# A change to a kernel

A Trainium2 kernel in Tile for eight cores. Each change is traced through the code before it is run; then its result is given, and at the end why.

## The inputs

From the reference program:

~~~python
kernel_name = 'mk_recurrent_d2_jaxref_r8_7bb7ac'
~~~

The reference program's inputs, by name, type and shape, before any split over the cores:

~~~text
L0_attn_x: bfloat16 [2, 1024, 128]
L0_attn_Wqkv: bfloat16 [128, 384]
L0_attn_bqkv: bfloat16 [384]
L0_attn_Wproj: bfloat16 [128, 128]
L0_attn_bproj: bfloat16 [128]
L0_ffn_norm_gamma: bfloat16 [128]
L0_ffn_slot_norm_gamma: bfloat16 [128]
L0_ffn_slot_embeds: bfloat16 [8, 64, 128]
L0_ffn_w1: bfloat16 [8, 128, 512]
L0_ffn_b1: bfloat16 [8, 512]
L0_ffn_w2: bfloat16 [8, 512, 128]
L0_ffn_b2: bfloat16 [8, 128]
L1_attn_w_qkv: bfloat16 [384, 128]
L1_attn_b_qkv: bfloat16 [384]
L1_attn_w_out: bfloat16 [128, 128]
L1_attn_b_out: bfloat16 [128]
L1_ffn_wg: bfloat16 [128, 16]
L1_ffn_bg: bfloat16 [16]
L1_ffn_w1: bfloat16 [16, 128, 32]
L1_ffn_b1: bfloat16 [16, 32]
L1_ffn_w2: bfloat16 [16, 32, 128]
L1_ffn_b2: bfloat16 [16, 128]
L1_ffn_gamma: bfloat16 [128]
L1_ffn_beta: bfloat16 [128]
~~~

## The kernel

This version passes the check below. Parts that the changes do not touch are left out, as marked.

~~~python
import numpy as np
import ml_dtypes
from concourse import mybir
import concourse.bass as bass
F16 = mybir.dt.float16
F32 = mybir.dt.float32
BF = mybir.dt.bfloat16
AF = mybir.ActivationFunctionType
ALU = mybir.AluOpType
AX = mybir.AxisListType
SC = float(8 ** -0.5)
NEG = -1.0e30
# ... lines 13 to 16 left out
def _tables():
    T, Dh = 1024, 8
# ... lines 19 to 23 left out
    S = sin[:, (f % 8) // 2].T
# ... lines 25 to 60 left out
    R = np.zeros((32, 2, 4, 32), np.float32)
# ... lines 62 to 84 left out
class Sched:
# ... lines 86 to 88 left out
    def node(self, eng, pieces, deps=(), prio=100, grp=None, alloc=None, free=(), t0=0.0, dur=None):
        n = Node()
        if callable(pieces):
            pieces = [(dur, pieces)]
        n.eng, n.pieces, n.deps, n.alloc, n.free = eng, pieces, [d for d in deps if d is not None], alloc, tuple(free)
        n.prio, n.grp, n.t0, n.start, n.end = prio, grp, t0, None, None
        n.dur = sum(d for d, _ in pieces)
        n.idx = len(self.nodes)
        self.nodes.append(n)
        return n
    def ext(self, t0, deps=(), dur=0.0):
# ... lines 100 to 110 left out
    def run(self):
        free_at = {e: self.base.get(e, 0.0) for e in ("DVE", "ACT", "POOL", "PE")}
        mode, grp = "full", [free_at["PE"]] * 4
# ... lines 114 to 118 left out
        while todo:
# ... lines 120 to 125 left out
            for n in todo:
                t = self.ready_at(n)
                if t is not None and t <= now + 1e-9:
                    if n.alloc is None or slots[n.alloc] > 0:
                        rdy.setdefault(n.eng, []).append(n)
            def go(n, t):
                n.start, n.end = t, t + n.dur
                todo.remove(n)
                if n.alloc:
                    slots[n.alloc] -= 1
                for tag in n.free:
                    rel.append((n.end + self.CROSS, tag))
            progress = False
            for n in rdy.get("ext", []):
                go(n, max(now, n.t0))
                progress = True
            for e in ("DVE", "ACT", "POOL"):
# ... lines 143 to 148 left out
            c = rdy.get("PE", [])
            row = sorted([n for n in c if n.grp is not None], key=lambda m: (m.prio, m.idx))
            full = sorted([n for n in c if n.grp is None], key=lambda m: (m.prio, m.idx))
            if mode == "row":
                if full and (not row or full[0].prio < row[0].prio):
                    if max(grp) <= now + 1e-9:
                        mode = "full"
                        free_at["PE"] = now + 0.11
                        progress = True
                else:
                    for n in row:
                        if grp[n.grp] <= now + 1e-9 and (n.alloc is None or slots[n.alloc] > 0):
# ... lines 161 to 163 left out
            elif free_at["PE"] <= now + 1e-9:
                if full and not (row and row[0].prio < full[0].prio and row[0].prio < self.urgent):
                    n = full[0]
                    go(n, now)
                    free_at["PE"] = n.end
# ... lines 169 to 176 left out
        for n in self.nodes:
            t = n.start
            for d, f in n.pieces:
                if f is not None:
                    out.append((t, n.idx, f))
# ... lines 182 to 186 left out
def kernel(tc, ins, outs):
# ... lines 188 to 204 left out
    with es:
        cp = es.enter_context(tc.sbuf_pool(name="const", bufs=1))
        wk = es.enter_context(tc.sbuf_pool(name="work", bufs=1))
        pp = es.enter_context(tc.sbuf_pool(name="pp", bufs=10))
        ps = es.enter_context(tc.psum_pool(name="ps", bufs=1))
        es.enter_context(tc.manual_schedule(engines={ET.PE, ET.DVE, ET.Activation}))
        def psB(shape, dt=F32, name="pB"):
            return ps.tile(shape, dt, name=name, tag="S", bufs=3)
        def psT(shape, dt=F32, name="pT"):
            return ps.tile(shape, dt, name=name, tag="T", bufs=4)
        def psM(shape, dt=F32, name="pM"):
            return ps.tile(shape, dt, name=name, tag="T", bufs=4)
        x = ins["L0_attn_x"]
# ... lines 218 to 224 stand in the diff
        nc.scalar.dma_start(out=b0[:], in_=ins["L0_attn_bqkv"][:].unsqueeze(0))
        se = cp.tile([128, 4, 128], BF, name="se")
        nc.scalar.dma_start(out=se[:], in_=ins["L0_ffn_slot_embeds"][:, :, :].rearrange("(c e) s d -> (e s) c d", e=2))
        pc = cp.tile([128, 112], F32, name="pc")
        nc.sync.dma_start(out=pc[:], in_=d_pc[bass.ds(j * 128, 128), :])
        cs = cp.tile([128, 512], F32, name="cs")
        nc.sync.dma_start(out=cs[:], in_=d_cs[bass.ds(j * 128, 128), :])
# ... lines 232 to 241 left out
        nc.sync.dma_start(out=w1s[:], in_=ins["L0_ffn_w1"][bass.ds(j * 2, 2), :, :].rearrange("e d h -> d e h"))
        b1r = cp.tile([1, 2, 512], BF, name="b1r")
        nc.sync.dma_start(out=b1r[:], in_=ins["L0_ffn_b1"][bass.ds(j * 2, 2), :].unsqueeze(0))
        w2s = cp.tile([128, 2, 4, 128], BF, name="w2s")
        nc.sync.dma_start(out=w2s[:], in_=ins["L0_ffn_w2"][bass.ds(j * 2, 2), :, :].rearrange("e (c p) d -> p e c d", p=128))
        b2r = cp.tile([1, 2, 128], BF, name="b2r")
        nc.sync.dma_start(out=b2r[:], in_=ins["L0_ffn_b2"][bass.ds(j * 2, 2), :].unsqueeze(0))
# ... lines 249 to 260 left out
        fw1 = cp.tile([128, 16, 32], BF, name="fw1")
        nc.sync.dma_start(out=fw1[:], in_=ins["L1_ffn_w1"][:, :, :].rearrange("e d f -> d e f"))
# ... lines 263 to 275 left out
        nhalf = cp.tile([128, 8], F32, name="nhalf")
        nc.vector.memset(nhalf[:], -0.5)
        one4 = cp.tile([128, 8], F32, name="one4")
        nc.vector.memset(one4[:], 1.0)
# ... lines 280 to 287 left out
        warm = cp.tile([128, 8], F32, name="warm")
        nc.gpsimd.tensor_tensor(out=warm[:, 0:2], in0=one4[:, 0:2], in1=nhalf[:, 0:2], op=ALU.pow)
        nc.scalar.activation(warm[:, 4:6], one4[:, 0:2], AF.Exp)
# ... lines 291 to 311 left out
        def qkv_bias(br, brs, name):
            q = QKV()
            q.name, q.br, q.brs = name, br, brs
            q.pK = psB([128, 2, 256], name="pK" + name)
            q.pQ = psT([128, 2, 256], name="pQ" + name)
            q.pV = psB([128, 2, 128], name="pV" + name)
# ... lines 318 to 322 left out
            q.send = wk.tile([128, 2, 272], F16, name="send" + name)
            q.va = q.send[:, :, 128:272].rearrange("p t (h n) -> p t h n", n=9)
            nc.gpsimd.memset(q.va[:, :, :, 8:9], 1.0)
            return q
        def qkv_mm(q, xT, W, Ws):
            for (pt, o) in ((q.pK, 128), (q.pQ, 0)):
                nc.tensor.matmul(pt[:, 0, :], lhsT=W[:, o:o + 128], rhs=xT[:], start=False, stop=False)
                nc.tensor.matmul(pt[:, 1, :], lhsT=Ws[:, o:o + 128], rhs=xT[:], start=False, stop=True)
                if o:
                    for t in range(2):
                        nc.tensor.matmul(q.pV[:, t, :], lhsT=xT[:, t * 128:t * 128 + 128], rhs=W[:, 256:384], start=False, stop=(t == 1))
        def v_evac(q):
            nc.scalar.activation(q.va[:, :, :, 0:8], q.pV[:].rearrange("p t (h n) -> p t h n", n=8), AF.Copy)
# ... lines 336 to 342 left out
        def q_alloc(q):
            q.Qr = wk.tile([128, 2, 128], F16, name="Qr" + q.name)
            q.Qx = wk.tile([128, 2, 4, 128], F16, name="Qx" + q.name)
            q.Qd = wk.tile([128, 3, 4, 128], F16, name="Qd" + q.name)
            q.Ks = [wk.tile([128, 9, 128], F16, name=f"Ks{s}{q.name}") for s in range(2)]
# ... lines 348 to 357 left out
        def k_own(q, s):
            a, c = sc(s)
            nc.scalar.activation(q.Ks[s][:, 0:2, :], q.send[:, :, 0:128], AF.Identity, scale=a, bias=c)
        class KV:
# ... lines 362 to 366 left out
            def kx(self, s, eng):
                a, c = sc(s)
                eng.tensor_scalar(out=self.q.Ks[s][:, 2:6, :], in0=self.rv[:, bass.ds(b * 4, 4), 0, 0:128], scalar1=a, scalar2=c, op0=ALU.mult, op1=ALU.add)
            def kd(self, s):
# ... lines 371 to 376 left out
            def vd(self, d):
                for t in range(2):
                        nc.gpsimd.tensor_scalar(out=self.q.Vd[:, d, t:t + 1, :], in0=self.srcs[d][:, :, 128:272], scalar1=pc[:, 72 + 2 * d + t:73 + 2 * d + t], scalar2=None, op0=ALU.mult)
            def vs(self):
# ... lines 381 to 383 left out
        class Attn:
# ... lines 385 to 406 left out
            def s_unit(self, S, kind, g, i, deps, prio):
# ... lines 408 to 428 left out
                f = S.node("PE", self.fills(psB, h, mm), deps=deps, prio=prio, grp=i, alloc="S")
                return S.node("DVE", red, deps=[f], prio=prio, free=["S"], dur=0.6 if n == 4 else 0.465)
            def combine(self, S, g, i0, ni, deps, prio):
                s, hh = g // 2, g % 2
                def c1():
                    mt = wk.tile([128, 2, 9 * ni], F32, name="mt" + self.name, tag=f"mt{ni}", bufs=2)
                    nc.vector.tensor_tensor(out=mt[:], in0=self.Ms[s][:, hh, i0:i0 + ni].rearrange("p i c -> p (i c)").unsqueeze(1).to_broadcast([128, 2, 9 * ni]),
                                            in1=pc[:, 0:72].rearrange("p (t c) -> p t c", t=2)[:, :, 0:9 * ni], op=ALU.add)
# ... lines 437 to 439 left out
                n1 = S.node("DVE", c1, deps=deps, prio=prio, dur=0.35)
                h = {}
                r = slice(32 * i0, 32 * (i0 + ni))
                def c2():
                    pm = psT([128, 2, 128], name="pm")
# ... lines 445 to 448 left out
                n2 = S.node("PE", c2, deps=[n1], prio=prio, alloc="T", dur=0.45)
                n3 = S.node("ACT", lambda: nc.scalar.activation(self.Qa[r, :, g, :], h["pm"][r], AF.Copy), deps=[n2], prio=prio, free=["T"], dur=0.265)
                def c4():
                    for d in range(3):
                        nc.gpsimd.tensor_copy(self.Qad[r, d:d + 1, g, :], self.Qa[r, bass.ds(u_of(d), 1), g, :])
                n4 = S.node("POOL", c4, deps=[n3], prio=prio, dur=0.75)
                return n3, n4
            def t_unit(self, S, kind, g, i, deps, prio, pvdeps):
# ... lines 457 to 462 left out
                if kind == "X":
                    mm = [(c128(c), Ks[rows(i), 2 + c, :], Qa[rows(i), 1, g, :], 0.107) for c in range(4)]
                    pvs = [(128 * c, 2 + c, 4 * i + g) for c in range(4)]
                elif kind == "Y":
# ... lines 467 to 469 left out
                    pvs = [(128 * c, sl, 4 * i + g) for c, sl in enumerate((0, 1, 6, 7))]
                else:
                    w = 256
                    mm = [(lambda bk: bk[:, 0:256], Ks[rows(i), 8, :], Qad[rows(i), 2, 2 * s:2 * s + 2, :], 0.214)]
                    pvs = [(128 * h2, 8, 4 * i + 2 * s + h2) for h2 in range(2)]
                h = {}
                def ex():
                    h["P"] = pp.tile([128, 512], F16, name="P")
                    nc.scalar.activation(h["P"][:, 0:w], h["bank"][:, 0:w], AF.Exp, scale=SC)
                def pv():
                    O, P = self.O, h["P"]
                    for col, slot, hd in pvs:
                        if slot >= 6:
                            nc.tensor.matmul(O[:, :, hd, :], lhsT=P[:, col:col + 128], rhs=q.Vd[:, slot - 6, :, 9 * hd:9 * hd + 9], start=False, stop=False)
                        else:
                            v = q.send[:, slot, 128 + 9 * hd:137 + 9 * hd] if slot < 2 else q.Vs[:, slot - 2, 9 * hd:9 * hd + 9]
                            nc.tensor.matmul(O[:, 0 if slot == 0 else 1, hd, :], lhsT=P[:, col:col + 128], rhs=v, start=False, stop=False)
                tag = "T"
                f = S.node("PE", self.fills(psT, h, mm), deps=deps, prio=prio, grp=i, alloc="T")
                early = (g, i // 2, kind) in self.early
                x = S.node("ACT", ex, deps=[f] + ([] if early else self.tdeps), prio=prio, free=["T"], alloc="P", dur=0.48 if w == 512 else 0.265)
                if early:
                    self.exps.append(x)
                return S.node("PE", pv, deps=[x] + pvdeps, prio=prio + 400, free=["P"], dur=0.03 * len(pvs))
            early = ()
            def build(self, S, qx, kown, kx, kd, qd, vs, vd, tdeps):
                self.tdeps, self.exps = tdeps, []
                W, pvs, zd = {}, [], {}
                pr = 100
                for s in range(2):
                    for i in range(4):
                        W[(s, i)] = self.s_unit(S, "W", 2 * s, i, [qx, kown[s]], 100 + i if s == 0 else 190 + i)
                pr = 110
                for g in range(4):
                    s = g // 2
                    for i0, ni in (((0, 2), (2, 2)) if g in (0, 3) else ((0, 4),)):
                        rs = [self.s_unit(S, "X", g, i0 + k, [qx, kx[s]], pr + 5 * k) for k in range(ni)]
                        rs += [self.s_unit(S, "E", g, i0 + k, [qd, kd[s]], pr + 10 + 5 * k) for k in range(ni)]
                        na, nd = self.combine(S, g, i0, ni, rs + [W[(s, i0 + k)] for k in range(ni)], pr + 11)
                        pr += 10 * ni
                        tp = 400 + pr
                        for k in range(ni):
                            pvs.append(self.t_unit(S, "X", g, i0 + k, [na, kx[s]], tp + k, [vs]))
                        for k in range(ni):
                            pvs.append(self.t_unit(S, "Y", g, i0 + k, [na, nd, kown[s], kd[s]], tp + 4 + k, vd[:2]))
                        for k in range(ni):
                            if g % 2 == 0:
                                zd[(s, i0 + k)] = nd
                            else:
                                pvs.append(self.t_unit(S, "Z", g, i0 + k, [nd, zd[(s, i0 + k)], kd[s]], tp + 8 + k, vd[2:]))
                return pvs
# ... lines 521 to 523 left out
        def attn_out(O, Wp, bp, name):
            rl = wk.tile([128, 2, 16], F32, name="rl" + name)
            nc.vector.reciprocal(out=rl[:], in_=O[:, :, :, 8])
            on = wk.tile([128, 2, 16, 8], F16, name="on" + name)
            nc.vector.tensor_tensor(out=on[:].rearrange("p t h n -> p (t h) n"), in0=O[:, :, :, 0:8].rearrange("p t h n -> p (t h) n"),
                                    in1=rl[:].rearrange("p t h -> p (t h)").unsqueeze(2).to_broadcast([128, 32, 8]), op=ALU.mult)
            pt = psB([128, 2, 128], F16, name="pot")
            pso = psB([128, 2, 128], name="pso")
            for t in range(2):
                nc.tensor.matmul(pso[:, t, :], lhsT=ones_bf[:, 0:128], rhs=bp[:], start=(t == 0), stop=False)
            for t in range(2):
# ... lines 535 to 541 stand in the diff
        def bn(src, name):
            st = wk.tile([128, 2, 6], F32, name="st" + name)
            mv = wk.tile([128, 2, 2], F32, name="mv" + name)
            for t in range(2):
                nc.vector.bn_stats(out=st[:, t, :], in_=src[:, t, :])
            for t in range(2):
                nc.vector.bn_aggr(out=mv[:, t, :], in_=st[:, t, :])
# ... lines 549 to 558 stand in the diff
                nc.vector.tensor_scalar(out=dst[:, t, :], in0=src[:, t, :], scalar1=mv[:, t, 0:1], scalar2=rs[:, t:t + 1],
                                        op0=ALU.subtract, op1=ALU.mult)
        W1 = cp.tile([128, 512], BF, name="W1")
        W1s = cp.tile([128, 256], BF, name="W1s")
        b1qs = cp.tile([1, 256], BF, name="b1qs")
        wg32 = cp.tile([128, 16], F32, name="wg32")
        bg32 = cp.tile([1, 16], F32, name="bg32")
        fb132 = cp.tile([128, 4], F32, name="fb132")
        gbh = cp.tile([128, 2, 128], F32, name="gbh")
        def f_w1a():
            pw = psT([128, 4, 128], BF, name="pw")
# ... lines 570 to 575 left out
        def f_w1b():
# ... lines 577 to 580 left out
            nc.gpsimd.tensor_copy(fb132[:], fb1[:])
            nc.gpsimd.tensor_scalar(out=gbh[:], in0=gb[:], scalar1=0.5, scalar2=None, op0=ALU.mult)
        recv0 = wk.tile([128, 16, 272], F16, name="recv0")
# ... lines 584 to 586 left out
        sq = wk.tile([128, 128], F32, name="sq")
        for c in range(4):
            nc.scalar.activation(sq[:], se[:, c, :], AF.Square, accum_out=ss[:, c:c + 1])
        mv0 = bn(x_own, "0")
        ve4 = wk.tile([128, 2, 2], F32, name="ve4")
# ... lines 592 to 599 stand in the diff
        swap_w(b0s[:], b0[:, 0:256], nc.vector)
        q0 = qkv_bias(b0, b0s, "0")
        at0 = Attn(q0)
        xh = wk.tile([128, 2, 128], F16, name="xh")
        normalize(xh, x_own, mv0, rs4[:, 0, :])
        nbz = wk.tile([128, 2], F32, name="nbz")
        nc.vector.scalar_tensor_tensor(out=nbz[:], in0=mv0[:, :, 0], scalar=-1.0, in1=rs4[:, 1, :], op0=ALU.mult, op1=ALU.mult)
        z = wk.tile([128, 2, 128], F16, name="z")
        for t in range(2):
            nc.scalar.activation(z[:, t, :], x_own[:, t, :], AF.Identity, scale=rs4[:, 1, t:t + 1], bias=nbz[:, t:t + 1])
        pxt = psM([128, 2, 128], F16, name="pxt")
        for t in range(2):
            nc.tensor.transpose(pxt[:, t, :], xh[:, t, :], I16[:])
        xT = wk.tile([128, 256], F16, name="xT")
        nc.vector.tensor_copy(xT[:], pxt[:].rearrange("p t k -> p (t k)"))
# ... lines 615 to 632 stand in the diff
            cc.wait_inc(sd, 16, acquire=[zr[:]])
        gg = wk.tile([128, 2], F32, name="gg")
        nc.vector.tensor_copy(gg[:], gcol[:])
        gp = wk.tile([128, 1], F32, name="gp")
        nc.vector.scalar_tensor_tensor(out=gp[:], in0=gg[:, 0:1], scalar=float(128 ** 0.5), in1=gg[:, 1:2], op0=ALU.mult, op1=ALU.mult)
# ... lines 638 to 658 left out
        def qkv_nodes(S, q, kv, t_kv, first=0):
            qr = S.node("DVE", lambda: q_rope(q), prio=1, dur=1.1)
            qx = S.node("DVE", lambda: q_mask(q), deps=[qr], prio=2, dur=0.8)
            qd = S.node("POOL", lambda: q_dyn(q), deps=[qx], prio=2, dur=1.65)
            kown = [None] * first + [S.node("ACT", (lambda s=s: k_own(q, s)), prio=3 + s, dur=0.5) for s in range(first, 2)]
            ar = S.ext(t_kv)
            kx = [S.node("DVE", lambda: kv.kx(0, nc.vector), deps=[ar], prio=5, dur=0.33),
                  S.node("POOL", lambda: kv.kx(1, nc.gpsimd), deps=[ar], prio=40, dur=1.5)]
            kd = [S.node("ACT", lambda: kv.kd(0), deps=[ar], prio=6, dur=1.2),
                  S.node("POOL", lambda: kv.kd(1), deps=[ar], prio=41, dur=1.5)]
            vs = S.node("POOL", kv.vs, deps=[ar], prio=119, dur=0.65)
            vd = [S.node("POOL", (lambda d=d: kv.vd(d)), deps=[ar], prio=125, dur=1.25) for d in range(3)]
            return qx, kown, kx, kd, qd, vs, vd
        S = Sched({"S": 3, "T": 4, "P": 10}, {"ACT": 0.0, "DVE": 0.3})
        S.urgent = 0
        kv0 = KV(q0, recv0)
        h = {}
        q_alloc(q0)
        ops0 = qkv_nodes(S, q0, kv0, 5.4)
# ... lines 678 to 680 left out
        def n_psn():
            h["psn"] = psT([128, 4, 128], F16, name="psn")
# ... lines 683 to 685 left out
        x2_ = S.node("PE", n_psn, deps=[x1_], prio=0, alloc="T", dur=0.43)
        nsn = S.node("ACT", lambda: nc.scalar.activation(snT[:], h["psn"][:].rearrange("p c k -> p (c k)"), AF.Copy, scale=gp[:]), deps=[x2_], prio=0, free=["T"], dur=0.57)
        nso = S.node("POOL", lambda: nc.gpsimd.tensor_copy(snTo[:], snT[:, bass.ds(j * 128, 128)]), deps=[nsn], prio=0, dur=0.24)
        w1_ = S.node("PE", f_w1a, deps=[], prio=60, alloc="T", dur=0.43, t0=3.0)
        w2_ = S.node("ACT", f_w1a2, deps=[w1_], prio=60, free=["T"], dur=0.5)
        S.node("POOL", f_w1b, deps=[w2_], prio=900, dur=3.0, t0=14.0)
        cexp, cts = [], []
        for t in range(2):
            def n_pcb(t=t):
                h["pcb", t] = psT([128, 512], name="pcb")
# ... lines 696 to 699 left out
            def n_cexp(t=t):
                nc.scalar.activation(Cb[:, t, :], h["pcb", t][:], AF.Exp, bias=h["nm", t][:], accum_out=csum[:, t:t + 1])
            def n_pct(t=t):
                h["pct", t] = psT([128, 4, 128], F16, name="pct")
                for c in range(4):
                    nc.tensor.transpose(h["pct", t][:, c, :], Cb[:, t, 128 * c:128 * c + 128], I16[:])
            a1 = S.node("PE", n_pcb, deps=[nsn], prio=10 + t, alloc="T", dur=0.43)
            a2 = S.node("DVE", n_nm, deps=[a1], prio=10 + t, dur=0.6)
            a3 = S.node("ACT", n_cexp, deps=[a2], prio=10 + t, free=["T"], dur=0.67)
            a4 = S.node("PE", n_pct, deps=[a3], prio=30 + t, alloc="T", dur=0.43)
            a5 = S.node("ACT", (lambda t=t: nc.scalar.activation(CT[:, t], h["pct", t][:], AF.Copy)), deps=[a4], prio=30 + t, free=["T"], dur=0.48)
            cexp.append(a3)
            cts.append(a5)
        azt, az = S.ext(3.1), S.ext(7.0)
        dm, de = [], []
        for k in range(2):
            def n_pl(k=k):
                h["pl", k] = psT([128, 512], name="pl")
                nc.tensor.matmul(h["pl", k][:].rearrange("p (r c) -> p r c", r=2), lhsT=snTo[:], rhs=zTr[:, bass.ds(b * 4 + 2 * k, 2), :], start=True, stop=True)
            a1 = S.node("PE", n_pl, deps=[nso, azt], prio=0, alloc="T", dur=0.43)
            dm.append(S.node("DVE", (lambda k=k: nc.vector.tensor_reduce(out=mx2[:, k:k + 1], in_=h["pl", k][:], op=ALU.max, axis=AX.X)), deps=[a1], prio=0, dur=0.6))
        dn = S.node("DVE", lambda: nc.vector.tensor_reduce(out=nmx[:], in_=mx2[:], op=ALU.max, axis=AX.X, negate=True), deps=dm, prio=0, dur=0.08)
        for k in range(2):
            de.append(S.node("ACT", (lambda k=k: nc.scalar.activation(DT[:, 512 * k:512 * k + 512], h["pl", k][:], AF.Exp, bias=nmx[:], accum_out=dsum[:, k:k + 1])), deps=[dn], prio=0, free=["T"], dur=0.67))
        def n_pd():
            h["pd"] = psT([128, 8, 128], F16, name="pd")
            for c in range(8):
                nc.tensor.transpose(h["pd"][:, c, :], DT[:, 128 * c:128 * c + 128], I16[:])
        def n_rds():
            nc.vector.tensor_reduce(out=rds[:], in_=dsum[:], op=ALU.add, axis=AX.X)
            nc.vector.reciprocal(out=rds[:], in_=rds[:])
        def n_psl():
            h["psl"] = psT([128, 128], name="psl")
            for n in range(8):
                nc.tensor.matmul(h["psl"][:], lhsT=Dm[:, n, :], rhs=zr[:, bass.ds(b * 4 + n // 2, 1), n % 2, :], start=(n == 0), stop=(n == 7))
        def n_pst():
            h["pst"] = psT([128, 128], F16, name="pst")
            nc.tensor.transpose(h["pst"][:], slo[:], I16[:])
        def n_ph():
            ph = h["ph"] = psT([128, 8, 64], name="ph")
# ... lines 740 to 747 left out
        def n_peo():
            h["peo"] = psT([128, 128], name="peo")
# ... lines 750 to 754 left out
        def n_eog():
            with tc.collective(replica_groups=RG, shared_outs=[eor[:]], sems=1) as cc:
                (s_,) = cc.sems
                cc.remote_dma_broadcast_einops(eor[:], eo[:], remote_sem=s_, repeat="R p c -> S p R c")
                cc.wait_inc(s_, 16, acquire=[eor[:]])
        c1 = S.node("PE", n_pd, deps=de, prio=0, alloc="T", dur=0.86)
        c2 = S.node("ACT", lambda: nc.scalar.activation(Dm[:], h["pd"][:], AF.Copy), deps=[c1], prio=0, free=["T"], dur=0.91)
        c2b = S.node("DVE", n_rds, deps=de, prio=0, dur=0.3)
        c3 = S.node("PE", n_psl, deps=[c2, az], prio=0, alloc="T", dur=0.86)
        c4 = S.node("ACT", lambda: nc.scalar.activation(slo[:], h["psl"][:], AF.Copy, scale=rds[:]), deps=[c3, c2b], prio=0, free=["T"], dur=0.25)
        c5 = S.node("PE", n_pst, deps=[c4], prio=0, alloc="T", dur=0.11)
        c6 = S.node("ACT", lambda: nc.scalar.activation(slT[:], h["pst"][:], AF.Copy, scale=gg[:, 0:1]), deps=[c5], prio=0, free=["T"], dur=0.25)
        gl = S.node("ACT", lambda: nc.scalar.activation(warm[:, 6:8], one4[:, 0:2], AF.Gelu), deps=de + cexp + [c6], prio=0, dur=1.4)
        EARLY = [(0, 0, "X"), (0, 0, "Y")]
        c7 = S.node("PE", n_ph, deps=[c6], prio=0, alloc="T", dur=1.0)
        c8 = S.node("ACT", lambda: nc.scalar.activation(hT[:], h["ph"][:], AF.Gelu), deps=[c7, gl], prio=0, free=["T"], dur=0.48)
        el = S.node("ACT", lambda: nc.scalar.activation(warm[:, 6:8], one4[:, 0:2], AF.Exp), deps=[c8], prio=0, dur=1.4)
        c9 = S.node("PE", n_peo, deps=[c8], prio=20, alloc="T", dur=0.7)
        c10 = S.node("ACT", lambda: nc.scalar.activation(eo[:], h["peo"][:], AF.Copy), deps=[c9], prio=20, free=["T"], dur=0.2)
# ... lines 774 to 778 left out
        def n_pf():
            pf = h["pf"] = psT([128, 2, 128], name="pf")
            for t in range(2):
                for c in range(4):
                    nc.tensor.matmul(pf[:, t, :], lhsT=CT[:, t, c, :], rhs=eor[:, bass.ds(b * 4 + c, 1), :], start=(c == 0), stop=(c == 3))
# ... lines 784 to 789 left out
        d1 = S.node("DVE", n_hrs, deps=cexp, prio=390, dur=0.3)
        d2 = S.node("PE", n_pf, deps=cts + [aeo], prio=390, alloc="T", dur=0.9)
        d3 = S.node("ACT", n_th, deps=[d2, d1, el], prio=390, dur=0.52)
        d4 = S.node("DVE", n_u0, deps=[d3], prio=390, free=["T"], dur=0.53)
        S.node("DVE", lambda: nc.vector.scalar_tensor_tensor(out=g0[:], in0=th0[:], scalar=1.0, in1=u0[:], op0=ALU.add, op1=ALU.mult), deps=[d3, d4], prio=390, dur=0.35)
        qx, kown, kx, kd, qd, vs, vd = ops0
        at0.early = EARLY
        at0.build(S, qx, kown, kx, kd, qd, vs, vd, [el])
# ... lines 798 to 804 left out
        nc.vector.tensor_tensor(out=x1[:], in0=sg[:], in1=x_own[:], op=ALU.add)
        px1p = psT([128, 2, 128], name="px1p")
# ... lines 807 to 811 left out
        def pair(ap):
            return ap.rearrange("p k (t q) -> p t q k", t=2)
        q1 = qkv_bias(b1q, b1qs, "1")
        at1 = Attn(q1)
# ... lines 816 to 821 left out
        px1 = psM([128, 2, 128], F16, name="px1")
        for t in range(2):
            nc.tensor.transpose(px1[:, t, :], xh16[:, t, :], I16[:])
        xT1 = wk.tile([128, 256], F16, name="xT1")
        nc.vector.tensor_copy(xT1[:], px1[:].rearrange("p t k -> p (t k)"))
# ... lines 827 to 846 stand in the diff
            cc.wait_inc(s1_, 16, acquire=[recv1[:]])
        R = {}
        v = wk.tile([128, 10, 16], F32, name="v")
        vsub = wk.tile([128, 8, 4], F32, name="vsub")
        vR = wk.tile([128, 2, 512], F32, name="vR")
# ... lines 852 to 855 left out
        for _ in range(9):
            STEP.append(float(np.float32(STEP[-1] / 33.0)))
# ... lines 858 to 863 left out
        sel = wk.tile([128, 2, 16], F16, name="sel")
        hs = wk.tile([128, 2, 4, 128], F16, name="hs")
        selT = wk.tile([16, 2, 128], F16, name="selT")
        uz = wk.tile([128, 2, 128], F32, name="uz")
        tz = wk.tile([128, 2, 128], F32, name="tz")
# ... lines 869 to 875 stand in the diff
        qx, kown, kx, kd, qd, vs, vd = qkv_nodes(S, q1, kv1, 4.1, 1)
        RP = 90
        t8 = wk.tile([128, 2, 8], F32, name="t8")
        nl = wk.tile([128, 2], F32, name="nl")
        ee = wk.tile([128, 2, 16], F32, name="ee")
# ... lines 881 to 883 left out
        def r_prt():
            prt = h["prt"] = psT([128, 2, 16], name="prt")
# ... lines 886 to 896 left out
        def r_ee():
            for t in range(2):
                nc.scalar.activation(ee[:, t, :], h["prt"][:, t, :], AF.Exp, bias=nl[:, t:t + 1], accum_out=esum[:, t:t + 1])
# ... lines 900 to 903 left out
        def r_rg():
            with tc.collective(replica_groups=RG, shared_outs=[rrecv[:]], sems=1) as cc:
                (s2_,) = cc.sems
                cc.remote_dma_broadcast_einops(rrecv[:], mm[:].rearrange("p t e -> p (t e)"), remote_sem=s2_, repeat="R p c -> S p R c")
                cc.wait_inc(s2_, 16, acquire=[rrecv[:]])
        def r_v():
            mo = rrecv[:, bass.ds(b * 4, 4), :]
            nc.vector.scalar_tensor_tensor(out=den[:], in0=rrecv[:, bass.ds(4 - b * 4, 4), :], scalar=1e-6, in1=mo, op0=ALU.add, op1=ALU.add)
            e4 = bass.ds(j * 4, 4)
            nc.vector.reciprocal(out=vsub[:], in_=den[:].rearrange("p r (t e) -> p (r t) e", t=2)[:, :, e4])
            ro = rrecv[:].rearrange("p r (t e) -> p (r t) e", t=2)
            nc.vector.tensor_tensor(out=vsub[:], in0=ro[:, bass.ds(b * 8, 8), e4], in1=vsub[:], op=ALU.mult)
        def r_vf():
            nc.vector.reciprocal(out=den[:], in_=den[:])
            nc.vector.tensor_tensor(out=vf, in0=rrecv[:, bass.ds(b * 4, 4), :], in1=den[:], op=ALU.mult)
        def r_rep(q):
# ... lines 920 to 928 stand in the diff
        ar = S.ext(0.0, deps=[n], dur=3.0)
        nv = S.node("DVE", r_v, deps=[ar], prio=RP, dur=0.8)
        nvf = S.node("DVE", r_vf, deps=[nv], prio=230, dur=1.1)
        nrep = [S.node("POOL", (lambda q=q: r_rep(q)), deps=[nv], prio=1, dur=0.55) for q in range(2)]
        nown = S.node("POOL", r_own, deps=[nvf], prio=3, dur=0.2)
        vr_ = []
        for q in range(2):
            def r_t(q=q):
                h["pvr", q] = psT([128, 4, 128], F32, name="pvr")
                for c in range(4):
                    nc.tensor.transpose(h["pvr", q][:, c, :], vrep[:, 4 * q + c].rearrange("p e k -> p (e k)"), I32[:])
            n = S.node("PE", r_t, deps=[nrep[q]], prio=RP, alloc="T", dur=0.95)
            vr_.append(S.node("ACT", (lambda q=q: nc.scalar.activation(vR[:, q, :], h["pvr", q][:].rearrange("p c k -> p (c k)"), AF.Copy)), deps=[n], prio=RP, free=["T"], dur=0.48))
        R["thr"] = wk.tile([128, 1], F32, name="thr0")
        R["lo"] = wk.tile([128, 1], F32, name="lo")
        def r_init():
            nc.vector.memset(R["lo"][:], 0.0)
            nc.vector.tensor_scalar(out=R["thr"][:], in0=pc[:, 104:105], scalar1=STEP[1], scalar2=None, op0=ALU.mult)
        nthr = S.node("DVE", r_init, prio=RP, dur=0.1)
        nlo = nthr
        for it in range(NP):
            st, st2 = STEP[it + 1], STEP[it + 2]
            def r_ca(it=it):
                h["ca"] = wk.tile([128, 1], F32, name=f"ca{it}")
                nc.scalar.activation(junkA[:], vR[:, 1, :], AF.Sign, scale=-1.0, bias=R["thr"][:], accum_out=h["ca"][:])
            def r_cb(it=it):
                h["cb"] = wk.tile([128, 1], F32, name=f"cb{it}")
                nc.vector.tensor_scalar(out=junk[:], in0=vR[:, 0, :], scalar1=R["thr"][:], scalar2=-255.75, op0=ALU.is_ge, op1=ALU.add, accum_out=h["cb"][:])
            def r_sg(it=it):
                h["sg"] = wk.tile([128, 1], F32, name=f"sg{it}")
                nc.scalar.activation(h["sg"][:], h["ca"][:], AF.Sign, scale=-0.5, bias=h["cb"][:])
            def r_pn(it=it):
                h["pn"] = psT([128, 1], name="pn")
                nc.tensor.matmul(h["pn"][:], lhsT=gsum[:, 0:128], rhs=h["sg"][:], start=True, stop=True)
            def r_e(it=it, st=st, st2=st2):
                h["l4"] = wk.tile([128, 1], F32, name=f"l4{it}")
                nc.vector.tensor_scalar(out=h["l4"][:], in0=R["lo"][:], scalar1=16 * st, scalar2=None, op0=ALU.add)
                h["e"] = wk.tile([128, 1], F32, name=f"e{it}")
                nc.vector.scalar_tensor_tensor(out=h["e"][:], in0=pc[:, 104:105], scalar=st2, in1=h["l4"][:], op0=ALU.mult, op1=ALU.add)
            def r_nt(it=it, st=st):
                R["thr"] = wk.tile([128, 1], F32, name=f"thr{it + 1}")
                nc.scalar.activation(R["thr"][:], h["pn"][:], AF.Identity, scale=0.5 * st, bias=h["e"][:])
            def r_lo(it=it, st=st):
                R["lo"] = wk.tile([128, 1], F32, name=f"lo{it}")
                nc.vector.scalar_tensor_tensor(out=R["lo"][:], in0=h["pn"][:], scalar=0.5 * st, in1=h["l4"][:], op0=ALU.mult, op1=ALU.add)
            a2 = S.node("ACT", r_ca, deps=[nthr, vr_[1]], prio=RP, dur=0.71)
            a3 = S.node("DVE", r_cb, deps=[nthr, vr_[0]], prio=RP, dur=0.66)
            a1 = S.node("DVE", r_e, deps=[nlo, a3], prio=RP, dur=0.27)
            a4 = S.node("ACT", r_sg, deps=[a2, a3], prio=RP, dur=0.2)
            a5 = S.node("PE", r_pn, deps=[a4], prio=RP, alloc="T", dur=0.15)
            if it + 1 < NP:
                nthr = S.node("ACT", r_nt, deps=[a5, a1], prio=RP, dur=0.2)
            nlo = S.node("DVE", r_lo, deps=[a5, a1] + ([nthr] if it + 1 < NP else []), prio=RP, free=["T"], dur=0.08)
        prev = nlo
        def r_dd():
            lo, step = R["lo"], STEP[NP]
# ... lines 985 to 988 left out
            nc.vector.tensor_scalar(out=lh[:, 1:2], in0=lo[:], scalar1=gt[:, 0:1], scalar2=1e-30, op0=ALU.add, op1=ALU.max)
# ... lines 990 to 993 left out
            R["dd"] = dd
        def r_pth():
            h["pth"] = psT([128, 8], name="pth")
            nc.tensor.matmul(h["pth"][:], lhsT=ones32[:], rhs=R["dd"][:].rearrange("p q e -> p (q e)"), start=True, stop=True)
        def r_tg():
            with tc.collective(replica_groups=RG, shared_outs=[trecv[:]], sems=1) as cc:
                (s3_,) = cc.sems
                cc.remote_dma_broadcast_einops(trecv[:], tsh[:], remote_sem=s3_, repeat="R p c -> S p R c")
                cc.wait_inc(s3_, 16, acquire=[trecv[:]])
        def r_cls():
            nc.vector.tensor_copy(th[:].rearrange("p q (r e) -> p r q e", r=4), trecv[:, bass.ds(b * 4, 4), :].rearrange("p r (q e) -> p r q e", q=2))
# ... lines 1005 to 1007 left out
        def r_pu():
            pu = h["pu"] = psT([128, 2, 16], name="pu")
# ... lines 1010 to 1015 left out
        def r_sel():
            nc.vector.scalar_tensor_tensor(out=sel[:], in0=h["pu"][:], scalar=512.0, in1=c2[:, 8:10, :], op0=ALU.is_lt, op1=ALU.mult)
            nc.vector.tensor_tensor(out=sel[:], in0=sel[:], in1=ge[:, 1, 8:10, :], op=ALU.add)
        def r_pst2():
            h["pst2"] = psT([16, 2, 128], F16, name="pst2")
            for tt in range(2):
                nc.tensor.transpose(h["pst2"][:, tt, :], sel[:, tt, :], I16[:])
        n = S.node("DVE", r_dd, deps=[prev], prio=RP, dur=0.5)
        n = S.node("PE", r_pth, deps=[n], prio=RP, alloc="T", dur=0.15)
        n = S.node("ACT", lambda: nc.scalar.activation(tsh[:], h["pth"][:], AF.Copy), deps=[n], prio=RP, free=["T"], dur=0.2)
        n = S.node("POOL", r_tg, deps=[n], prio=0, dur=0.1)
        n = S.ext(0.0, deps=[n], dur=3.0)
        ncl = S.node("DVE", r_cls, deps=[n, nown], prio=RP, dur=0.9)
        n = S.node("PE", r_pu, deps=[ncl], prio=RP, alloc="T", dur=0.9)
        nsel = S.node("DVE", r_sel, deps=[n], prio=RP, free=["T"], dur=0.25)
        n = S.node("PE", r_pst2, deps=[nsel], prio=RP, alloc="T", dur=0.22)
        nst = S.node("ACT", lambda: nc.scalar.activation(pair(selT[:]), h["pst2"][:].rearrange("p t (q k) -> p t q k", k=2), AF.Copy), deps=[n], prio=RP, free=["T"], dur=0.26)
        nh = []
        for t in range(2):
            def r_pse(t=t):
                h["pse", t] = psT([128, 4, 128], F32, name="pse")
                for c in range(4):
                    nc.tensor.matmul(h["pse", t][:, c, :], lhsT=ex[:, c, :], rhs=selT[:, t, :], start=(c == 0), stop=(c == 3))
            n = S.node("PE", r_pse, deps=[nst], prio=RP, alloc="T", dur=0.43)
            nh.append(S.node("DVE", (lambda t=t: nc.vector.tensor_tensor(out=hs[:, t], in0=h["pse", t][:], in1=hT1[:, :, t, :], op=ALU.mult)), deps=[n], prio=RP, free=["T"], dur=0.6))
        def r_pfo0():
            pfo = h["pfo"] = psT([128, 2, 128], name="pfo")
# ... lines 1043 to 1045 left out
        def r_pfo():
            pfo = h["pfo"]
            for k in range(2):
                nc.tensor.matmul(pfo[:, k, :], lhsT=selT[:, k, :], rhs=fb2[:], start=False, stop=False)
                for c in range(4):
# ... lines 1051 to 1061 stand in the diff
        def r_gb():
            for t in range(2):
# ... lines 1064 to 1076 stand in the diff
        def o_rl():
            O = at1.O
            nc.vector.reciprocal(out=rl[:], in_=O[:, :, :, 8])
            nc.vector.tensor_tensor(out=on[:].rearrange("p t h n -> p (t h) n"), in0=O[:, :, :, 0:8].rearrange("p t h n -> p (t h) n"),
                                    in1=rl[:].rearrange("p t h -> p (t h)").unsqueeze(2).to_broadcast([128, 32, 8]), op=ALU.mult)
        def o_pt():
            h["pot"] = psB([128, 2, 128], F16, name="pot")
            for t in range(2):
                nc.tensor.transpose(h["pot"][:, t, :], on[:, t].rearrange("p h n -> p (h n)"), I16[:])
        def o_pso():
            pso = h["pso"] = psB([128, 2, 128], name="pso")
# ... lines 1088 to 1091 left out
        n = S.node("PE", at1.finish, deps=pvs, prio=380, dur=0.2)
        n = S.node("DVE", o_rl, deps=[n], prio=380, dur=0.7)
        n = S.node("PE", o_pt, deps=[n], prio=380, alloc="S", dur=0.22)
        n = S.node("ACT", lambda: nc.scalar.activation(pair(oT[:]), h["pot"][:].rearrange("p t (q k) -> p t q k", k=2), AF.Copy), deps=[n], prio=380, dur=0.27)
        S.node("PE", o_pso, deps=[n], prio=380, dur=0.45)
# ... lines 1097 to 1100 left out
        nc.vector.tensor_tensor(out=yo[:], in0=sg1[:], in1=x1p[:], op=ALU.add)
        yr = wk.tile([128, 8, 2, 128], BF, name="yr")
        with tc.collective(replica_groups=RG, shared_outs=[yr[:]], sems=1) as cc:
            (s_,) = cc.sems
            cc.remote_dma_broadcast_einops(yr[:], yo[:], remote_sem=s_, repeat="R p t c -> S p R t c")
            cc.wait_inc(s_, 16, acquire=[yr[:]])
# ... lines 1107 to 1110 left out
~~~

## The check

Each version is built for the chip and then run in the instruction-level simulator with its race detector on. The run must end, and the outputs must be finite and agree with the reference within bounds. A version can fail by a data race, a semaphore race, a deadlock, NaN or inf, wrong values, a read of memory that it has not written, or a refusal by the build. The simulator fills memory that was never written with NaN and refuses most reads of bytes that still belong to an earlier tile. Tile gives a tile its slot at its first write; tiles of one tag take their slots in the order in which the code first writes them, while other ready work may be reordered; a deadlock over slots is found when the kernel is built.

## Change 1, to the kernel above

~~~diff
--- before.py
+++ after.py
@@ -218,7 +218,7 @@
         xf = x[:, :, :].rearrange("b t d -> (b t) d")
         x_own = cp.tile([128, 2, 128], BF, name="x_own")
         nc.sync.dma_start(out=x_own[:, 0, :], in_=xf[bass.ds(b * 1024 + j * 128, 128), :])
-        nc.sync.dma_start(out=x_own[:, 1, :], in_=xf[bass.ds(b * 1024 + 896 - j * 128, 128), :])
+        nc.scalar.dma_start(out=x_own[:, 1, :], in_=xf[bass.ds(b * 1024 + 896 - j * 128, 128), :])
         W0 = cp.tile([128, 384], BF, name="W0")
         nc.scalar.dma_start(out=W0[:], in_=ins["L0_attn_Wqkv"][:, :])
         b0 = cp.tile([1, 384], BF, name="b0")
@@ -535,7 +535,6 @@
                 nc.tensor.transpose(pt[:, t, :], on[:, t].rearrange("p h n -> p (h n)"), I16[:])
             oT = wk.tile([128, 2, 128], F16, name="oT" + name)
             nc.scalar.activation(oT[:], pt[:], AF.Copy)
-            nc.scalar.activation(warm[:, 6:8], one4[:, 0:2], AF.Gelu)
             for t in range(2):
                 nc.tensor.matmul(pso[:, t, :], lhsT=oT[:, t, :], rhs=Wp, start=False, stop=(t == 1))
             return pso
@@ -549,10 +548,8 @@
             return mv
         def layer_norm_stats(src, name):
             mv = bn(src, name)
-            ve = wk.tile([128, 2], F32, name="ve" + name)
-            nc.vector.tensor_scalar(out=ve[:], in0=mv[:, :, 1], scalar1=1e-5, scalar2=None, op0=ALU.add)
             rs = wk.tile([128, 2], F32, name="rs" + name)
-            nc.gpsimd.tensor_tensor(out=rs[:], in0=ve[:], in1=nhalf[:, 0:2], op=ALU.pow)
+            nc.gpsimd.tensor_scalar(out=rs[:], in0=mv[:, :, 1], scalar1=1e-5, scalar2=-0.5, op0=ALU.add, op1=ALU.pow)
             return mv, rs
         def normalize(dst, src, mv, rs):
             for t in range(2):
@@ -592,8 +589,8 @@
         nc.vector.tensor_scalar(out=ve4[:, 0, :], in0=mv0[:, :, 1], scalar1=1e-5, scalar2=None, op0=ALU.add)
         nc.vector.scalar_tensor_tensor(out=ve4[:, 1, :], in0=ve4[:, 0, :], scalar=1e-24 / 128, in1=mv0[:, :, 1], op0=ALU.mult, op1=ALU.max)
         rs4 = wk.tile([128, 2, 2], F32, name="rs4")
-        for a in range(2):
-            nc.gpsimd.tensor_tensor(out=rs4[:, a, :], in0=ve4[:, a, :], in1=nhalf[:, 0:2], op=ALU.pow)
+        nc.gpsimd.tensor_scalar(out=rs4[:, 0, :], in0=mv0[:, :, 1], scalar1=1e-5, scalar2=-0.5, op0=ALU.add, op1=ALU.pow)
+        nc.gpsimd.tensor_tensor(out=rs4[:, 1, :], in0=ve4[:, 1, :], in1=nhalf[:, 0:2], op=ALU.pow)
         W0s = cp.tile([128, 256], BF, name="W0s")
         swap_w(W0s[:], W0[:, 0:256], nc.vector)
         b0s = cp.tile([1, 256], BF, name="b0s")
@@ -615,18 +612,18 @@
         nc.vector.tensor_scalar(out=ss[:], in0=ss[:], scalar1=1e-24, scalar2=None, op0=ALU.max)
         sr = wk.tile([128, 4], F32, name="sr")
         nc.gpsimd.tensor_tensor(out=sr[:], in0=ss[:], in1=nhalf[:, 0:4], op=ALU.pow)
-        pzt = psB([128, 2, 128], F16, name="pzt")
+        qkv_mm(q0, xT, W0, W0s)
+        v_evac(q0)
+        pzt = psT([128, 2, 128], F16, name="pzt")
         for t in range(2):
             nc.tensor.transpose(pzt[:, t, :], z[:, t, :], I16[:])
         zT = wk.tile([128, 256], F16, name="zT")
         nc.scalar.activation(zT[:], pzt[:].rearrange("p t k -> p (t k)"), AF.Copy)
-        qkv_mm(q0, xT, W0, W0s)
-        v_evac(q0)
         rope(q0.pK, q0.send[:, :, 0:128], "k0")
         with tc.collective(replica_groups=RG, shared_outs=[zTr[:], recv0[:], zr[:]], sems=3) as cc:
             sa, sb, sd = cc.sems
+            cc.remote_dma_broadcast_einops(recv0[:], q0.send[:], remote_sem=sb, repeat="R p t c -> S p (R t) c")
             cc.remote_dma_broadcast_einops(zTr[:], zT[:], remote_sem=sa, repeat="R p c -> S p R c")
-            cc.remote_dma_broadcast_einops(recv0[:], q0.send[:], remote_sem=sb, repeat="R p t c -> S p (R t) c")
             cc.remote_dma_broadcast_einops(zr[:], z[:], remote_sem=sd, repeat="R p t c -> S p R t c")
             cc.wait_inc(sa, 16, acquire=[zTr[:]])
             cc.wait_inc(sb, 16, acquire=[recv0[:]])
@@ -827,20 +824,15 @@
         qkv_mm(q1, xT1, W1, W1s)
         v_evac(q1)
         hT1 = wk.tile([128, 4, 2, 128], F16, name="hT1")
-        for c in range(4):
-            pf1 = psT([128, 256], name="pf1")
-            nc.tensor.matmul(pf1[:], lhsT=fw1[:, 4 * c:4 * c + 4, :].rearrange("p e f -> p (e f)"), rhs=xT1[:], start=True, stop=True)
-            nc.scalar.activation(pair(hT1[:, c]), pf1[:].rearrange("p (t q k) -> p t q k", t=2, k=2), AF.Gelu, bias=fb132[:, c:c + 1])
         rope(q1.pK, q1.send[:, :, 0:128], "k1")
         normalize(xh1, x1, mv1, rs1)
         px32 = psT([128, 2, 128], F32, name="px32")
         for t in range(2):
             nc.tensor.transpose(px32[:, t, :], xh1[:, t, :], I32[:])
+        q_alloc(q1)
+        k_own(q1, 0)
         xT32 = wk.tile([128, 256], F32, name="xT32")
         nc.scalar.activation(xT32[:], px32[:].rearrange("p t k -> p (t k)"), AF.Copy)
-        q_alloc(q1)
-        k_own(q1, 0)
-        nc.scalar.activation(warm[:, 6:8], one4[:, 0:2], AF.Exp)
         with tc.collective(replica_groups=RG, shared_outs=[recv1[:]], sems=1) as cc:
             (s1_,) = cc.sems
             cc.remote_dma_broadcast_einops(recv1[:], q1.send[:], remote_sem=s1_, repeat="R p t c -> S p (R t) c")
@@ -869,7 +861,7 @@
         g1 = wk.tile([128, 2, 128], F32, name="g1")
         den = wk.tile([128, 4, 32], F32, name="den")
         vf = v[:, 0:8].rearrange("p (r t) e -> p r (t e)", t=2)
-        S = Sched({"S": 3, "T": 4, "P": 10}, {"ACT": 2.7, "PE": 0.8})
+        S = Sched({"S": 3, "T": 4, "P": 10}, {"ACT": 1.1, "PE": 0.6})
         S.urgent = 0
         kv1 = KV(q1, recv1)
         h = {}
@@ -920,9 +912,22 @@
             nc.gpsimd.tensor_copy(vrep[:, 4 * q:4 * q + 4], vsub[:, 4 * q:4 * q + 4].unsqueeze(3).to_broadcast([128, 4, 4, 32]))
         def r_own():
             nc.gpsimd.tensor_copy(v[:, 8:10].rearrange("p t e -> p (t e)").unsqueeze(1), vf[:, bass.ds(j, 1), :])
-        n = S.node("PE", r_prt, prio=0, alloc="T", dur=0.8)
+        n = S.node("PE", r_prt, t0=1.1, prio=0, alloc="T", dur=0.8)
         nlg = S.node("DVE", r_lg, deps=[n], prio=0, dur=0.4)
         nee = S.node("ACT", r_ee, deps=[nlg], prio=0, dur=0.6)
+        gx = S.node("ACT", lambda: nc.scalar.activation(warm[:, 6:8], one4[:, 0:2], AF.Gelu), deps=[nee], prio=7, dur=1.4)
+        gs = []
+        for q in range(2):
+            def r_pf1(q=q):
+                h["pf1", q] = psT([128, 2, 256], name="pf1")
+                for c in range(2):
+                    nc.tensor.matmul(h["pf1", q][:, c, :], lhsT=fw1[:, 8 * q + 4 * c:8 * q + 4 * c + 4, :].rearrange("p e f -> p (e f)"), rhs=xT1[:], start=(c == 0), stop=(c == 1))
+            def r_gelu(q=q):
+                for c in range(2):
+                    nc.scalar.activation(pair(hT1[:, 2 * q + c]), h["pf1", q][:, c, :].rearrange("p (t q k) -> p t q k", t=2, k=2), AF.Gelu, bias=fb132[:, 2 * q + c:2 * q + c + 1])
+            n1 = S.node("PE", r_pf1, prio=105, alloc="T", dur=0.43)
+            gs.append(S.node("ACT", r_gelu, deps=[n1, gx], prio=7, free=["T"], dur=0.72))
+        el1 = S.node("ACT", lambda: nc.scalar.activation(warm[:, 6:8], one4[:, 0:2], AF.Exp), deps=gs, prio=7, dur=1.4)
         nmk = S.node("DVE", r_mk, deps=[nlg], prio=0, dur=0.27)
         n = S.node("DVE", r_mm, deps=[nee, nmk], prio=0, free=["T"], dur=0.3)
         n = S.node("POOL", r_rg, deps=[n], prio=0, dur=0.1)
@@ -1051,11 +1056,9 @@
                     nc.tensor.matmul(pfo[:, k, :], lhsT=hs[:, k, c, :], rhs=fw2[:, c, :], start=False, stop=(c == 3 and k == 1))
         def r_z1():
             R["mvz"] = bn(h["pfo"], "z")
-            R["vez"] = wk.tile([128, 2], F32, name="vez")
-            nc.vector.tensor_scalar(out=R["vez"][:], in0=R["mvz"][:, :, 1], scalar1=1e-5, scalar2=None, op0=ALU.add)
         def r_pow():
             R["rsz"] = wk.tile([128, 2], F32, name="rsz")
-            nc.gpsimd.tensor_tensor(out=R["rsz"][:], in0=R["vez"][:], in1=nhalf[:, 0:2], op=ALU.pow)
+            nc.gpsimd.tensor_scalar(out=R["rsz"][:], in0=R["mvz"][:, :, 1], scalar1=1e-5, scalar2=-0.5, op0=ALU.add, op1=ALU.pow)
         def r_ga():
             for t in range(2):
                 nc.vector.scalar_tensor_tensor(out=uz[:, t, :], in0=h["pfo"][:, t, :], scalar=R["mvz"][:, t, 0:1], in1=gbh[:, 0, :], op0=ALU.subtract, op1=ALU.mult)
@@ -1064,13 +1067,13 @@
                 nc.vector.scalar_tensor_tensor(out=uz[:, t, :], in0=uz[:, t, :], scalar=R["rsz"][:, t:t + 1], in1=gbh[:, 1, :], op0=ALU.mult, op1=ALU.add)
         n0 = S.node("PE", r_pfo0, deps=[nst], prio=RP, alloc="T", dur=0.4)
         n = S.node("PE", r_pfo, deps=nh + [nst, n0], prio=RP, dur=1.1)
-        nz = S.node("DVE", r_z1, deps=[n], prio=RP, dur=0.9)
+        nz = S.node("DVE", r_z1, deps=[n], prio=RP, dur=0.7)
         n = S.node("POOL", r_pow, deps=[nz], prio=0, dur=0.67)
         n2 = S.node("DVE", r_ga, deps=[nz], prio=RP, free=["T"], dur=0.45)
         nu = S.node("DVE", r_gb, deps=[n, n2], prio=RP, dur=0.45)
         nt = S.node("ACT", lambda: nc.scalar.activation(tz[:], uz[:], AF.Tanh), deps=[nu], prio=RP, dur=0.27)
         S.node("DVE", lambda: nc.vector.scalar_tensor_tensor(out=g1[:], in0=tz[:], scalar=1.0, in1=uz[:], op0=ALU.add, op1=ALU.mult), deps=[nt], prio=RP, dur=0.33)
-        pvs = at1.build(S, qx, kown, kx, kd, qd, vs, vd, [])
+        pvs = at1.build(S, qx, kown, kx, kd, qd, vs, vd, [el1])
         rl = wk.tile([128, 2, 16], F32, name="rl1")
         on = wk.tile([128, 2, 16, 8], F16, name="on1")
         oT = wk.tile([128, 2, 128], F16, name="oT1")
~~~

### Trace

1. The hunks in order.
 - `x_own[:, 1, :]` is loaded from the scalar queue instead of sync.
 - `attn_out` loses a Gelu into `warm[:, 6:8]`.
 - `layer_norm_stats` replaces `ve` plus a tensor_tensor pow with one `nc.gpsimd.tensor_scalar` (add, pow).
 - `rs4` row 0 gets the same form; row 1 keeps the tensor_tensor.
 - `qkv_mm`/`v_evac` move ahead of `pzt`, and `pzt` goes from tag S to tag T; the `recv0` broadcast is issued before `zTr`.
 - Layer 1 loses its four inline `pf1` matmul/Gelu pairs and its Exp warmer; `q_alloc`/`k_own` move before `xT32`.
 - The second Sched gets new base times.
 - `r_prt` gets `t0=1.1`; new nodes `gx`, two `r_pf1`/`r_gelu` pairs and `el1` appear.
 - `r_z1`/`r_pow` lose `vez`.
 - `nz` gets a shorter duration, and build receives `[el1]`.

2. The load of `x_own`. The halves are `[:, 0, :]` and `[:, 1, :]`, disjoint bytes. Source rows are unchanged: for j = 0 they begin at 896. The first reader, `bn(x_own, "0")`, touches both halves, and Tile orders it after both transfers. The scalar queue is a hardware-descriptor issuer, which the Trainium skill's DMA page allows for plain copies.

3. The removed Gelu and Exp warmers. Both wrote `warm[:, 6:8]`, and no printed line reads `warm`. Could a wrong activation table be left active? The ScalarE page states that a compiler pass puts a load before each activation needing one, so warmers only shift the time of a load.

4. The new pow form. `mv` is F32 `[128, 2, 2]`; `mv[:, :, 1]` is `[128, 2]` with a step of 8 bytes, in SBUF, so GpSimd may read it. The output `rs` or `rs4[:, 0, :]` is `[128, 2]`. Scalars are immediates: (var + 1e-5)^-0.5, the old value. GpSimd already runs pow in tensor_tensor and two-op tensor_scalar (`kx` with `nc.gpsimd`), both F32 arithmetic. Is a dropped tile still read? `ve` was local. `ve4[:, 0, :]` is still written and feeds `ve4[:, 1, :]`, which the row 1 pow reads. Both rows of `rs4` are written before `normalize`, `nbz` and `z`.

5. `vez` in the tail. `r_pow` now reads `R["mvz"]`, set in `r_z1`; node `r_pow` depends on `nz`, so the closure runs after that name exists. `r_gb` reads `rsz` with deps `[n, n2]`, n being `r_pow`. This closes.

6. The layer 0 reorder. `qkv_mm(q0, xT, ...)` needs `xT`, written above by VectorE, and the bias groups opened in `qkv_bias`. Nothing it needs came from `pzt`. `pzt` is F16 `[128, 2, 128]`, 512 bytes in one bank. Tag T writes before it are `pQ0` and `pxt`; `pzt` is third of four slots, so it fits without any release. A 2-byte transpose clears its bank's bits, yet that bank is not shared with `pQ0`, since each live tile has its own bank. `zT` is read by ScalarE before the scheduled nodes are emitted.

 Does T run dry in the first Sched while `pQ0` is live? `q_rope` is on VectorE at prio 1, ready at base 0.3, and depends on nothing; its release does not wait on a T allocation. `zT`'s copy and `xT`'s copy precede, so those slots come back too.

7. The swapped broadcasts. `recv0` uses `sb`, `zTr` uses `sa`, `zr` uses `sd`; each semaphore has its own wait of 16. `q0.send` is complete in program order before the collective: column 8 by memset, V by `v_evac`, K by `rope`. Swapping issue order lets no increment meet another's wait.

8. Layer 1 `k_own(q1, 0)` ahead of `xT32`. `q_alloc` defines `Ks` just before. `k_own` reads `q1.send[:, :, 0:128]`, written by `rope` earlier. On ScalarE it waits for VectorE's `rope`; VectorE then goes to `normalize`, which waits on neither. No cycle. `qkv_nodes(..., 1)` leaves `kown[0] = None`, and `node` filters None deps.

9. The new `pf1` arithmetic. The tile is F32 `[128, 2, 256]`: 2048 bytes, exactly one bank. Trips: q=0,c=0 reads experts 0:4; q=0,c=1 reads 4:8; q=1,c=1 reads 12:16. Destinations `2 * q + c` are 0, 1, 3, matching the old `4 * c` chunks, and the bias column matches. The first matmul has start, the second does not: by the PSUM page the first clears the whole bank's bits, so the second overwrites its clear columns 256:512. Input `[128, 2, 64, 2]` agrees with `pair(hT1[:, k])`. Keys `h["pf1", q]` and default arguments keep the trips apart.

10. Is `hT1` written before it is read? `nh` reads it with deps only on `r_pse`, so emission order matters: a reader emitted first would see unwritten bytes. `r_pf1` has no deps. PE base is 0.6 in mode full, and `urgent = 0` means full nodes there are not displaced by rows of positive prio. Thus q=0 runs at 0.6 and q=1 at about 1.03; `r_prt` follows near 1.46. `nee` ends roughly two units later, then `gx` and both Gelus at ScalarE prio 7, ahead of all but short prio 0 to 6 work. `nh` lies behind `nv`'s chain: the 3.0 gather of `ar`, NP search steps, and another 3.0 gather. The writer is emitted well before.

11. T slots in layer 1. Earlier holders are `px1p`, `pQ1`, `px1`, `px32`. `pf1` 0, `pf1` 1 and `prt` use three of the Sched's four. They hold until Gelu, which needs `gx`, `nee`, `nlg`, `prt`; could `prt` fail to get a slot? It is the third, and prio 0. `pQ1`'s reader `q_rope` is emitted at VectorE time 0, before `r_lg`, so a physical wait on that slot is met. The T units need `na`, after masks and combine, so they cannot take T before `pf1`. Their exp waits `el1`, which needs only the already allocated `pf1`. No cycle shows. The handling of `px1p` is partly in left-out lines; the old four `pf1` tiles already cycled the same tag there.

12. `t0=1.1` on a PE node: `ready_at` is left out, but `w1_` already carries `t0=3.0` on PE. The loop uses `n1`, so `n` still names `r_prt` and is rebound by `r_mm` and `r_rg` as before.

13. Forecast: each suspicion closed. The riskiest new access is `hT1` by `nh`, which has no dependency on `gs`; the free start of `r_pf1` at PE base 0.6 and the prio 7 of `r_gelu` place the write before two gathers. A pass is expected, with residual doubt on the slot order through unseen lines.

Verdict before the run: it passes the check (chance of passing: 85 in 100).

### Result

The version was refused by the build.

~~~text
AssertionError: tensor_scalar on nc.gpsimd: op0=add and op1=pow must each be one of bypass, add, subtract, mult, max, min, is_equal, is_gt, is_ge, is_le, is_lt, the Pool engine's TENSOR_SCALAR op set (neuron-cc: NCC_IXCG966 "Instruction engine check failed (Pool)"; a bit-vector op pair is a Vector-engine-only form there, NCC_IBIR766). not_equal and the bit-vector ops run on nc.vector.tensor_scalar; divide, pow, mod and abs_max on neither engine's tensor_scalar
~~~

## Trying a fix

The build refuses a `tensor_scalar` on `nc.gpsimd` with op0=add and op1=pow: pow is outside the printed Pool op set, and the message also rules it out for `nc.vector.tensor_scalar`. The change's new line in `layer_norm_stats` writes this pair, and so do the lines for `rs4[:, 0, :]` and `R["rsz"]`. The `kx` form cited in step 4 uses mult and add, both in the set; the old pow lines were `tensor_tensor`, which the build accepted. A repair can supply the eps sum by an allowed op and raise it through `tensor_tensor` with `nhalf`, at all three places. `ve4[:, 0, :]` already holds that sum. For the other two, a one-op add on `nc.gpsimd` keeps the sum off VectorE, as the change intended.

~~~diff
--- before.py
+++ after.py
@@ -550,5 +550,7 @@
             mv = bn(src, name)
             rs = wk.tile([128, 2], F32, name="rs" + name)
-            nc.gpsimd.tensor_scalar(out=rs[:], in0=mv[:, :, 1], scalar1=1e-5, scalar2=-0.5, op0=ALU.add, op1=ALU.pow)
+            ve = wk.tile([128, 2], F32, name="ve" + name)
+            nc.gpsimd.tensor_scalar(out=ve[:], in0=mv[:, :, 1], scalar1=1e-5, scalar2=None, op0=ALU.add)
+            nc.gpsimd.tensor_tensor(out=rs[:], in0=ve[:], in1=nhalf[:, 0:2], op=ALU.pow)
             return mv, rs
         def normalize(dst, src, mv, rs):
@@ -590,5 +592,5 @@
         nc.vector.scalar_tensor_tensor(out=ve4[:, 1, :], in0=ve4[:, 0, :], scalar=1e-24 / 128, in1=mv0[:, :, 1], op0=ALU.mult, op1=ALU.max)
         rs4 = wk.tile([128, 2, 2], F32, name="rs4")
-        nc.gpsimd.tensor_scalar(out=rs4[:, 0, :], in0=mv0[:, :, 1], scalar1=1e-5, scalar2=-0.5, op0=ALU.add, op1=ALU.pow)
+        nc.gpsimd.tensor_tensor(out=rs4[:, 0, :], in0=ve4[:, 0, :], in1=nhalf[:, 0:2], op=ALU.pow)
         nc.gpsimd.tensor_tensor(out=rs4[:, 1, :], in0=ve4[:, 1, :], in1=nhalf[:, 0:2], op=ALU.pow)
         W0s = cp.tile([128, 256], BF, name="W0s")
@@ -1059,5 +1061,7 @@
         def r_pow():
             R["rsz"] = wk.tile([128, 2], F32, name="rsz")
-            nc.gpsimd.tensor_scalar(out=R["rsz"][:], in0=R["mvz"][:, :, 1], scalar1=1e-5, scalar2=-0.5, op0=ALU.add, op1=ALU.pow)
+            R["vez"] = wk.tile([128, 2], F32, name="vez")
+            nc.gpsimd.tensor_scalar(out=R["vez"][:], in0=R["mvz"][:, :, 1], scalar1=1e-5, scalar2=None, op0=ALU.add)
+            nc.gpsimd.tensor_tensor(out=R["rsz"][:], in0=R["vez"][:], in1=nhalf[:, 0:2], op=ALU.pow)
         def r_ga():
             for t in range(2):
~~~

Every remaining pow is a `tensor_tensor` form that the earlier version built, and the one-op add on `nc.gpsimd` matches the accepted one-op mult for `gbh`. The sums and exponents are the old ones. `ve` and `vez` return at 8 bytes per partition, as before the change, so space is no worry. What remains is a second fault hidden by the refusal, most likely in the T slots around `pf1` or the moved `pzt`. The traced order speaks for a pass. Chance of passing: 84 in 100.

The patched version passed the check.

The run confirms that the refusal is gone and that it hid no second fault for this check; the patched version was not run on a chip. The patch cures the fault for the check and adds no needless order. What it gives up is the single fused Pool instruction: two places now need an add and a `tensor_tensor` on GpSimd, and `rs4[:, 0, :]` waits for VectorE's `ve4[:, 0, :]`. The three hunks were tested together, so none is proven alone.

## Why change 1 failed

An op set belongs to one instruction on one engine: each op of a GpSimd `tensor_scalar` must be in that instruction's set, whatever the engine runs in another instruction. The rule comes from the build's message. Before the change the printed powers on GpSimd were `tensor_tensor` calls with the tile `nhalf` as second input, which protected these lines.

On a chip. The build refuses this version, so no program exists and nothing reaches a chip.

The trace in hindsight. Step 4 went wrong: "GpSimd already runs pow in tensor_tensor and two-op tensor_scalar (`kx` with `nc.gpsimd`), both F32 arithmetic." It joined two separate permissions. `nhalf`, filled with -0.5 for that purpose, and the separate `ve` and `vez` adds hinted that an immediate exponent was not available, though the printed code does not state the op set. Step 5 then closed `r_pow` on names and dependencies, without asking whether its ops are legal.

Step 6 counts the slots rightly on the printed lines. Its "`zT` is read by ScalarE" is wrong: that activation reads `pzt` and writes `zT`. Step 11 is wrong that all three tiles "hold until Gelu": only the two `pf1` tiles do, while the slot of `prt` is freed by the `r_mm` node. Its claim that `el1` "needs only the already allocated `pf1`" is wrong too: both Gelus wait for `gx`, which waits for `nee` and so for `prt`. None of these slips bears on the refusal. The trace named no second fault, and the patched version passed with the lines of its other findings left as they were.

To carry over. When a change puts an op into a `tensor_scalar`, alone or fused with another, check each of op0 and op1 against that instruction's own op list on that engine; `pow` working in `tensor_tensor` does not make it legal there.
